# A change to a kernel

A Trainium2 kernel in raw Bass. Each change is traced through the code before it is run; then its result is given, and at the end why.

## The inputs

From the reference program:

~~~python
kernel_name = 'mk_macaron_d1_jaxref_r8_d07b52'
~~~

The reference program's inputs, by name, type and shape:

~~~text
L0_attn_x: float32 [4, 1024, 128]
L0_attn_w_qkv: float32 [128, 384]
L0_attn_w_proj: float32 [128, 128]
L0_ffn_router_w: float32 [128, 14]
L0_ffn_rms_w: float32 [14, 128]
L0_ffn_w1: float32 [14, 128, 256]
L0_ffn_w2: float32 [14, 256, 128]
L0_ffn_rms_w_s: float32 [2, 128]
L0_ffn_w1_s: float32 [2, 128, 256]
L0_ffn_w2_s: float32 [2, 256, 128]
~~~

## The kernel

This version passes the check below. Parts that the changes do not touch are left out, as marked.

~~~python
import math
from contextlib import ExitStack
import concourse.bass as bass
import numpy as np
from concourse import mybir
from concourse.alu_op_type import AluOpType as ALU
F32 = mybir.dt.float32
BF16 = mybir.dt.bfloat16
U32 = mybir.dt.uint32
I32 = mybir.dt.int32
ACT = mybir.ActivationFunctionType
AXX = mybir.AxisListType.X
P = 128
BATCH, SEQ, D = 4, 1024, 128
HEADS, DH = 16, 8
HID = 256
E_ROUTED, E_SHARED = 14, 2
EXPERTS = E_ROUTED + E_SHARED
LN_EPS, RMS_EPS, GATE_EPS = 1e-5, 1.1920929e-07, 1e-9
TILES = BATCH * SEQ // P
BT = SEQ // P
CT = 4
CHUNK = CT * P
CHUNKS = TILES // CT
HALVES = [(e, half) for e in range(E_ROUTED, EXPERTS) for half in range(2)]
NH = len(HALVES)
SHARED_OF = (NH * CHUNKS // 2, NH)
RING = 4
GROUPS = 2
GT = TILES // GROUPS
GC = CHUNKS // GROUPS
TOP_K = 2
# ... lines 33 to 66 left out
BANKS = first_pass_banks()
# ... lines 68 to 123 left out
def three_in_turn():
# ... lines 125 to 131 left out
    for b0, span, uses in ((0, FIRST_STEPS, []), *[(b, BODY_STEPS, USES) for b in range(BATCH - 1)],
                           (BATCH - 1, LAST_STEPS, USES_LAST)):
        last = span is LAST_STEPS
        for db, g, s in span:
# ... lines 136 to 138 left out
            for what in STEP_ORDER[s].split():
                if what == "b" and todo:
                    fills = [("bank", ((b0 + db) * UNITS + g + ahead) * NB + todo.pop(0))]
                elif what == "u":
# ... lines 143 to 145 left out
                for fill in fills:
                    if apart:
                        slot[fill] = 2 if fill[0] == "use" else fill[1] % 2
                    else:
                        slot[fill] = turn
                        turn = (turn + 1) % 3
                    held_by[fill] = holder[slot[fill]]
# ... lines 153 to 163 stand in the diff
NORMED_AT = 16
PROLOGUE_PAIRS = [17, 18, 19, 20, 21, 22]
DVE_PARTS = 4
STEPS_ADD_AT = [0, 1, 2, 3]
# ... lines 168 to 182 left out
LATER_CHOOSE = {(3, 4): (0, BT, 2)}
WEIGHTS_EARLY = 3
SCATTER_STEP = 0
LAST_CHUNKS = range(POOLS_LATER_CHUNKS.stop, CHUNKS)
# ... lines 187 to 194 stand in the diff
ROWS_STATS_AT = [0, 4, 5, 6]
def build(nc, x, x_rows, w_qkv, w_proj, router_w, rms_w, w1, w2, rms_w_s, w1_s, w2_s, alibi, out):
    ctx = ExitStack()
    with ctx:
        def sb(name, shape, dt=F32):
            return ctx.enter_context(nc.sbuf_tensor(name, shape, dt))
        def sem(name):
            return ctx.enter_context(nc.semaphore(name))
        xs = sb("xs", [P, TILES, D])
        w12 = sb("w12", [P, EXPERTS, 2 * HID])
# ... lines 205 to 207 left out
        rms_rows = sb("rms_rows", [EXPERTS, D])
        rms_cols = sb("rms_cols", [P, EXPERTS])
        wqkv = sb("wqkv", [P, 3 * D])
        wproj = sb("wproj", [P, D])
        ident = sb("ident", [P, P])
# ... lines 213 to 215 left out
        minus_half = sb("minus_half", [P, GT])
        ln_eps = sb("ln_eps", [P, GT])
        one = sb("one", [P, 1])
        stats = sb("stats", [P, GT, 6])
        mv = sb("mv", [P, TILES, 2])
        var_eps = sb("var_eps", [P, GT])
        rstd = sb("rstd", [P, GT])
        ms = sb("ms", [P, GT])
        rr = sb("rr", [P, TILES])
        mva = sb("mva", [P, BT, 2])
        inv_rms = sb("inv_rms", [P, TILES])
# ... lines 227 to 230 left out
        mx8 = sb("mx8", [P, GT, 8])
        ix8 = sb("ix8", [P, GT, 8], U32)
# ... lines 233 to 235 left out
        pos = [sb(f"pos{i}", [P, TOP_K, GT], U32) for i in range(GROUPS)]
# ... lines 237 to 264 left out
        lg = table(GT, E_ROUTED)
# ... lines 266 to 322 left out
        sorted_x = [nc.dram_tensor(f"sorted_x{i}", [RTILES * P, D], F32, kind="Internal").ap()
                    for i in range(GROUPS)]
        sorted_y = [nc.dram_tensor(f"sorted_y{i}", [RTILES * P, D], F32, kind="Internal").ap()
                    for i in range(GROUPS)]
# ... lines 327 to 330 left out
        banks = ctx.enter_context(nc.psum_tensor("banks", [P, 8, 512], F32))
        ps_h = [banks[:, i, :] for i in range(RING)]
        ps_y = [banks[:, 4 + i, :] for i in range(2)]
        ps_l = banks[:, 5, :]
# ... lines 335 to 343 stand in the diff
        ps_s = [banks[:, 2 * i:2 * i + 2, :] for i in range(2)]
        ps_in_turn = [banks[:, i, :] for i in (4, 5, 7)]
        ps_o = banks[:, 6, :]
        s_x = [sem(f"x_loaded{i}") for i in range(BATCH)]
        s_fill = [sem(f"sorted_filled{i}") for i in range(GROUPS)]
        s_wsh = sem("shared_weights_loaded")
        s_wrt = sem("routed_weights_loaded")
# ... lines 351 to 355 left out
        s_wready = sem("weights_ready")
        class Ffn:
            pass
        ffn = []
        for f in range(2):
# ... lines 361 to 366 stand in the diff
            o.xts = sem(f"f{f}_transposed_in_sbuf")
            o.lg = sem(f"f{f}_logits")
            o.lgs = sem(f"f{f}_logits_below_max")
# ... lines 370 to 376 left out
            o.pos = sem(f"f{f}_rows_known")
# ... lines 378 to 383 left out
            o.add = sem(f"f{f}_block_added")
            ffn.append(o)
# ... lines 386 to 419 left out
        def _(sp):
            def load_batch(b):
                sp.dma_start(xs[:, b * BT:(b + 1) * BT, :], x[:, b * BT:(b + 1) * BT, :]).then_inc(s_x[b], 16)
# ... lines 423 to 438 left out
            for dst, src in ((w1s[:, 0:E_ROUTED, :], w1.rearrange("e d f -> d e f")),
                             *[(w2s[:, 0:E_ROUTED, c, :], w2[:, c * P:(c + 1) * P, :].rearrange(
                                 "e p d -> p e d")) for c in range(2)]):
                sp.dma_start(dst, src).then_inc(s_wrt, 16)
# ... lines 443 to 524 left out
            sp.wait_ge(ffn[0].add, BLOCKS + DVE_PARTS // TOP_K)
# ... lines 526 to 544 left out
            for t in range(0, TILES, BLOCK):
                sp.wait_ge(ffn[1].add, t // BLOCK + 1)
                sp.wait_ge(ffn[1].acc, t // CT + 1)
# ... lines 548 to 550 left out
        def _(pool):
# ... lines 552 to 580 left out
            def powers(t0, n, rms):
                v = slice(t0, t0 + n)
                w = slice(0, n)
                nc.gpsimd.tensor_tensor(var_eps[:, w], (mv if rms else mva)[:, v, 1], ln_eps[:, w], ALU.add)
                pool.drain()
                nc.gpsimd.tensor_tensor(rstd[:, w], var_eps[:, w], minus_half[:, w], ALU.pow)
# ... lines 587 to 589 left out
                nc.gpsimd.tensor_tensor(ms[:, w], mv[:, v, 1], rstd[:, w], ALU.mult)
                pool.drain()
                nc.gpsimd.tensor_tensor(ms[:, w], ms[:, w], rstd[:, w], ALU.mult)
                pool.drain()
                nc.gpsimd.tensor_scalar(ms[:, w], ms[:, w], RMS_EPS, None, ALU.add)
                pool.drain()
                nc.gpsimd.tensor_tensor(rr[:, v], ms[:, w], minus_half[:, w], ALU.pow)
                pool.drain()
                nc.gpsimd.tensor_tensor(inv_rms[:, v], ms[:, w], rr[:, v], ALU.mult)
# ... lines 599 to 604 stand in the diff
                    pool.wait_ge(o.mv, b + 1)
                    powers(b * BT, BT, True)
                    chunks = range(b * BT // CT, (b + 1) * BT // CT)
                    if chunks[0] not in pools_chunks(f):
                        pool.drain().then_inc(o.rr, 1)
                        continue
                    for c in chunks:
                        for t in range(c * CT, (c + 1) * CT):
                            nc.gpsimd.tensor_scalar(xh_tile(f, t), xs[:, t, :], mv[:, t, 0:1], rr[:, t:t + 1],
                                                    ALU.subtract, ALU.mult)
                        pool.drain().then_inc(o.xh2, 1)
            def keep_pace(f, r, move):
                o = ffn[f]
                if r:
# ... lines 619 to 626 stand in the diff
                o = ffn[f]
                if first == 0:
                    pool.wait_ge(o.pos, r + 1)
                    pool.wait_ge(s_fill[r], 16 * -(-RTILES // TILES))
                for t in range(GT):
                    for k in range(TOP_K):
                        if not first <= TOP_K * t + k < end:
                            continue
                        n = MOVES * SCATTERS[GROUPS * f + r] + TOP_K * t + k
# ... lines 636 to 638 left out
                        nc.gpsimd.indirect_dma_start(
                            out=sorted_x[r], out_offset=bass.IndirectOffsetOnAxis(ap=pos[r][:, k, t:t + 1], axis=0),
                            in_=xh_tile(f, r * GT + t), in_offset=None).then_inc(s_moved[n % MOVE_SEMS], 16)
            def gather(f, r, first=0, end=MOVES):
                o = ffn[f]
# ... lines 644 to 646 left out
                for t in range(GT):
                    for k in range(TOP_K):
                        if not first <= TOP_K * t + k < end:
                            continue
                        n = MOVES * GATHERS[GROUPS * f + r] + TOP_K * t + k
                        pool.wait_ge(s_moved[n % MOVE_SEMS], 16 * (n // MOVE_SEMS))
                        nc.gpsimd.indirect_dma_start(
                            out=got_rows(f, r, k, t), out_offset=None, in_=sorted_y[r],
                            in_offset=bass.IndirectOffsetOnAxis(ap=pos[r][:, k, t:t + 1], axis=0),
# ... lines 656 to 664 left out
            def values(b):
                v = vst[:, :, :].rearrange("p t (h d) -> p t h d", d=DH)
                for jt in range(BT):
                    if not isinstance(b, int):
                        pool.wait_ge(s_pv, 2 + b * UNITS * NS - (BT - 1 - jt))
                    nc.gpsimd.tensor_tensor(vaug[:, jt, :, 0:DH], v[:, jt, :, :],
                                            one[:, :].unsqueeze(2).to_broadcast([P, HEADS, DH]),
                                            ALU.mult).then_inc(s_va, 1)
# ... lines 673 to 685 left out
            def pool_adds():
                pool.wait_ge(ffn[0].acc, CHUNKS)
                for i in range(DVE_PARTS, TOP_K * BLOCKS):
# ... lines 689 to 691 left out
                    for t in range(BLOCK * j, BLOCK * (j + 1)):
                        nc.gpsimd.tensor_scalar(got_rows(0, 1, k, t), got_rows(0, 1, k, t),
                                                gates[1][:, k, t:t + 1], None, ALU.mult)
                    pool.drain()
                    for t in range(BLOCK * j, BLOCK * (j + 1)):
                        rows = xs[:, GT + t, :]
# ... lines 698 to 704 stand in the diff
            nc.gpsimd.memset(vaug[:, :, :, DH:VW], 1.0)
            pool.drain()
            gather(0, 0, 0, GATHER_FIRST)
            norm(0)
# ... lines 709 to 713 left out
            with pool.Fori(0, BATCH - 1) as b:
                norm(b + 1)
                make_parts(b + 1, len(START) + b * len(USES), USES)
                pool.wait_ge(s_free, 2 + len(START) + b * len(USES) + [u[3] for u in USES].index("v1"))
                values(b + 1)
            ffn_norms(1, range(BATCH - 1))
            for r in range(GROUPS):
                scatter(1, r)
            for r in range(GROUPS):
                gather(1, r)
        @block.scalar
        def _(act):
            def transposed(f, i):
                o = ffn[f]
                act.wait_ge(o.xt, i - LAST_CHUNKS.start + 1 if f else i + 1)
                nc.scalar.activation(xT_homes[f][i], ps_tr(f, i), ACT.Copy).then_inc(o.xts, 1)
            def exps(f, r):
                act.wait_ge(ffn[f].lgs, r + 1)
                nc.scalar.activation(ex[:, :, :], below[:, :, :], ACT.Exp).then_inc(ffn[f].ex, 1)
            def run_ffn(f, prologue=False):
                o = ffn[f]
                shared = SHARED_OF[f]
                late, late_units = shared + ROUTED, NH * CHUNKS - shared
                def silu(n):
                    act.wait_ge(o.h, n + 1)
                    act.wait_ge(o.used, n + 1)
                    nc.scalar.activation(uu[n % RING], ps_h[n % RING], ACT.Silu).then_inc(o.u, 1)
                if f:
                    silu(0)
                    use(BATCH - 1, len(START) + (BATCH - 1) * len(USES) + len(USES_LAST), 1, "att1")
                    for n in range(1, shared):
                        silu(n)
                    for c in LAST_CHUNKS:
# ... lines 747 to 757 stand in the diff
                def bring(q):
                    act.wait_ge(o.pt, q + 1)
                    act.wait_ge(o.h, shared + q - 1)
                    nc.scalar.activation(xTp[q % 2][:, :], ps_tp[q % 2][:, 0:2 * P],
                                         ACT.Copy).then_inc(o.pe, 1)
                def pair_silu(q):
                    act.wait_ge(o.h, shared + q + 1)
                    act.wait_ge(o.used, RING + shared + q - 1)
                    nc.scalar.activation(uu[q % 2], ps_h[q % 2], ACT.Silu).then_inc(o.u, 1)
                def out_rows(q):
                    act.wait_ge(o.used, RING + shared + q + 1)
# ... lines 769 to 870 left out
        def _(dve):
            for f in range(2):
                dve.drain().then_inc(ffn[f].u, RING)
                dve.drain().then_inc(ffn[f].used, RING)
                dve.drain().then_inc(ffn[f].ye, 2)
                for i in range(2):
                    dve.drain().then_inc(ffn[f].ys[i], 16)
# ... lines 878 to 881 left out
            def scale_weights(experts):
                for e in experts:
                    nc.vector.tensor_scalar(w1s[:, e, :], w1s[:, e, :], rms_cols[:, e:e + 1], None, ALU.mult)
                dve.drain()
            def statistics(t0, n, to, means):
                for t in range(n):
                    nc.vector.bn_stats(stats[:, to % GT + t, :], xs[:, bass.ds(t0 + t, 1), :])
                dve.drain()
                for t in range(n):
                    nc.vector.bn_aggr(means[:, to + t, :], stats[:, to % GT + t, :])
            def batch_stats(f, b):
                statistics(b * BT, BT, b * BT, mv)
                dve.drain().then_inc(ffn[f].mv, 1)
            def root(dst, arg, tmp):
                nc.vector.tensor_scalar(dst.bitcast(I32), arg.bitcast(I32), -0.5, float(0x5f3759df),
                                        ALU.mult, ALU.add)
                dve.drain()
                for _ in range(3):
                    nc.vector.tensor_tensor(tmp, arg, dst, ALU.mult)
                    dve.drain()
                    nc.vector.scalar_tensor_tensor(tmp, tmp, -0.5, dst, ALU.mult, ALU.mult)
                    dve.drain()
                    nc.vector.scalar_tensor_tensor(dst, tmp, 1.5, dst, ALU.add, ALU.mult)
                    dve.drain()
            def row_scales(t0, n):
                v = slice(t0, t0 + n)
                arg, res, tmp = (roots[:, i, :, 0:n] for i in range(3))
                nc.vector.tensor_scalar(arg[:, 0, :], mv[:, v, 1], 1.0 + RMS_EPS, RMS_EPS * LN_EPS,
                                        ALU.mult, ALU.add)
                nc.vector.tensor_scalar(arg[:, 1, :], mv[:, v, 1], LN_EPS, None, ALU.add)
                dve.drain()
                root(res, arg, tmp)
                nc.vector.tensor_copy(rr[:, v], res[:, 0, :])
                nc.vector.tensor_tensor(tmp[:, 0, :], arg[:, 0, :], res[:, 0, :], ALU.mult)
                dve.drain()
# ... lines 917 to 925 stand in the diff
                dve.drain().then_inc(ffn[f].xh, 1)
            def add_part(f, r, i):
                j, k = i // TOP_K, i % TOP_K
                for s, count in moved(MOVES * GATHERS[GROUPS * f + r] + TOP_K * BLOCK * j, TOP_K * BLOCK):
                    dve.wait_ge(s, count)
                dve.drain()
                for t in range(BLOCK * j, BLOCK * (j + 1)):
                    rows = xs[:, r * GT + t, :]
                    nc.vector.scalar_tensor_tensor(rows, got_rows(f, r, k, t), gates[r][:, k, t:t + 1],
                                                   rows, ALU.mult, ALU.add)
                if k == TOP_K - 1:
                    dve.drain().then_inc(ffn[f].add, 1)
            def dispatch(f):
# ... lines 939 to 944 stand in the diff
                    nc.vector.tensor_tensor(
                        lg[:, tiles, :],
                        ps_lg(f, GC + chunks - 1).rearrange("p (r t e) -> p r t e", r=GROUPS, t=GT
                                                            )[:, 1, tiles, 0:E_ROUTED],
                        inv_rms[:, GT + first:GT + end].unsqueeze(2).to_broadcast(
                            [P, end - first, E_ROUTED]), ALU.mult)
                    dve.drain()
                    for t in range(first, end):
                        nc.vector.max(mx8[:, t, :], lg[:, t, :])
                    dve.drain()
                    for t in range(first, end):
                        nc.vector.max_index(ix8[:, t, :], mx8[:, t, :], lg[:, t, :])
                def choose(r, part):
                    inv = inv_rms[:, r * GT:(r + 1) * GT]
# ... lines 959 to 965 stand in the diff
                            inv.unsqueeze(2).to_broadcast([P, GT, E_ROUTED]), ALU.mult)
                        dve.drain()
                    if part == 0:
                        for t in range(GT // 2):
                            nc.vector.max(mx8[:, t, :], lg[:, t, :])
                    if part == 1:
                        for t in range(GT // 2, GT):
                            nc.vector.max(mx8[:, t, :], lg[:, t, :])
                        dve.drain()
                    if part == 2:
                        for t in range(GT // 2):
                            nc.vector.max_index(ix8[:, t, :], mx8[:, t, :], lg[:, t, :])
                    if part == 3:
                        for t in range(GT // 2, GT):
                            nc.vector.max_index(ix8[:, t, :], mx8[:, t, :], lg[:, t, :])
                    if part == 4:
                        dve.drain()
                        nc.vector.tensor_copy(ixf[:, :, :], ix8[:, :, 0:TOP_K])
                        dve.drain()
                        for j in range(TOP_K):
                            nc.vector.tensor_tensor(
                                hot[:, j, :, :], experts_row[:, :].unsqueeze(1).to_broadcast([P, GT, E_ROUTED]),
                                ixf[:, :, j:j + 1].to_broadcast([P, GT, E_ROUTED]), ALU.is_equal)
                        dve.drain()
                        nc.vector.tensor_tensor(chosen[:, :, :], hot[:, 0, :, :], hot[:, 1, :, :], ALU.add)
                        dve.drain().then_inc(o.cho, 1)
                        nc.vector.tensor_tensor(below[:, :, 0:E_ROUTED], lg[:, :, :],
                                                mx8[:, :, 0:1].to_broadcast([P, GT, E_ROUTED]), ALU.subtract)
                        nc.vector.tensor_tensor(below[:, :, E_ROUTED:E_ROUTED + 1], mx8[:, :, 1:2],
                                                mx8[:, :, 0:1], ALU.subtract)
                        dve.drain().then_inc(o.lgs, 1)
                def flat(a):
                    return a[:, :, :].rearrange("p e t -> p (e t)")
                def place(r, part):
# ... lines 1000 to 1033 left out
                    if part == 3:
                        nc.vector.tensor_reduce(posf[:, :, :], picked[:, :, :, :], axis=AXX, op=ALU.add)
                        dve.drain()
                        nc.vector.tensor_copy(pos[r][:, :, :], posf[:, :, :])
                        dve.drain().then_inc(o.pos, 1)
                    if part == 4:
                        nc.vector.tensor_tensor(
                            ended[:, :, :], ends[0:1, :].unsqueeze(1).to_broadcast([1, RTILES, E_ROUTED]),
                            tiles_row[:, :].unsqueeze(2).to_broadcast([1, RTILES, E_ROUTED]), ALU.is_le)
                        dve.drain()
                        nc.vector.tensor_reduce(tile_ef[:, :], ended[:, :, :], axis=AXX, op=ALU.add)
# ... lines 1045 to 1049 left out
                        nc.vector.scalar_tensor_tensor(pair_e[r][:, :], both[:, :, 1], float(EXPERTS),
                                                       both[:, :, 0], ALU.mult, ALU.add)
                        dve.drain()
                        dve.wait_ge(o.ex, r + 1)
                        nc.vector.tensor_reduce(esum[:, :], ex[:, :, 0:E_ROUTED], axis=AXX, op=ALU.add)
                        dve.drain()
                        nc.vector.scalar_tensor_tensor(esum[:, :], esum[:, :], GATE_EPS,
                                                       ex[:, :, E_ROUTED], ALU.mult, ALU.add)
                        dve.drain()
                        nc.vector.tensor_scalar(esum[:, :], esum[:, :], 1.0, 2.0, ALU.add, ALU.mult)
                        dve.drain()
                        nc.vector.reciprocal(gates[r][:, 0, :], esum[:, :])
# ... lines 1062 to 1069 stand in the diff
                def add_shared(c, n):
                    dve.drain()
                    dve.wait_ge(o.used, RING + n)
                    rows = xs[:, c * CT:(c + 1) * CT, :]
                    summed = ps_o if f == 0 and n > late else ps_y[0]
                    nc.vector.scalar_tensor_tensor(rows, summed.rearrange("p (t d) -> p t d", t=CT), 0.5,
                                                   rows, ALU.mult, ALU.add).then_inc(o.acc, 1)
                def pair_weights(q):
                    r, k = q // PAIRS, q % PAIRS
                    both = dve.value_load(pair_e[r][0:1, k:k + 1], min_val=0, max_val=EXPERTS * E_ROUTED - 1)
                    es = both % EXPERTS, both // EXPERTS
                    if q >= WEIGHTS or f == 0:
                        dve.wait_ge(o.used, RING + shared + q - WEIGHTS + 1)
                    for a in range(2):
                        last = nc.vector.tensor_copy(w12c[q % WEIGHTS][:, a:a + 1, :],
# ... lines 1085 to 1097 stand in the diff
                    link(0)
                    for q in range(WEIGHTS_EARLY):
                        pair_weights(q)
                    link(2)
                    dve.drain()
                    statistics(TILES - BT // 2, BT // 2, TILES - BT // 2, mv)
                    dve.drain()
                    row_scales(TILES - BT, BT)
                    for c in LAST_CHUNKS:
                        chunk_normed(f, c)
                    choose_tiles(BT, BT + CT, 3)
                    choose_tiles(BT + CT, GT, 4)
                    choose(1, 4)
                    add_shared(0, NH)
                    for part in range(4):
                        place(1, part)
# ... lines 1114 to 1132 stand in the diff
                for q in range(ROUTED):
                    if WEIGHTS <= q + WEIGHTS - 1 < ROUTED:
                        pair_weights(q + WEIGHTS - 1)
                    k = q - PAIRS
                    if k in ADD_AT[f]:
                        add_part(f, 0, ADD_AT[f].index(k))
                    if prologue and k in STATS_PAIRS:
                        at = STATS_PAIRS.index(k) * BT // len(STATS_PAIRS)
                        statistics(at, BT // len(STATS_PAIRS), at, mva)
                        if k == STATS_PAIRS[-1]:
                            dve.drain().then_inc(s_mv, 1)
                    if prologue and k == NORMED_AT:
                        normed(0)
                    if prologue:
                        for kind, part in PARTS_AT_PAIR.get(k, ()):
                            first_parts(kind, part)
                def late_unit(m):
                    if m >= NH and m % NH == (1 if f or m < HOLE_UNITS else 0):
                        add_shared((shared + m) // NH - 1, late + m // NH * NH)
                def finish():
                    add_shared(CHUNKS - 1, late + late_units)
# ... lines 1154 to 1156 left out
                for m in range(late_units if f else HOLE_UNITS):
                    late_unit(m)
                    if f and m in LATE_ADD_FIRST:
                        add_part(f, 0, len(ADD_AT[f]) + LATE_ADD_FIRST.index(m))
# ... lines 1161 to 1177 left out
            def reduce_bank(u, parity, n):
                pieces, half = BANKS[n]
# ... lines 1180 to 1191 left out
            def use(b, base, i, g, name, u_next):
# ... lines 1193 to 1196 left out
                if name[:-1] == "l":
                    tiles = slice(BT * int(name[-1]), BT * int(name[-1]) + BT)
# ... lines 1199 to 1218 left out
                elif name[0] == "o":
# ... lines 1220 to 1224 left out
                    nc.vector.tensor_tensor(
# ... lines 1226 to 1228 left out
                        ALU.mult).then_inc(s_free, 1)
                else:
                    rows = xs[:, bass.ds(b * BT + 4 * int(name[-1]), 4), :]
                    nc.vector.tensor_tensor(rows, ps_m.rearrange("p (t d) -> p t d", t=4), rows,
                                            ALU.add).then_inc(s_free, 1)
            def first_parts(kind, part):
                src, parts = (qf, qp) if kind == "q" else (kf, kp)
                if part == 0:
                    if kind == "q":
                        dve.wait_ge(s_alw, 16)
                    dve.wait_ge(s_free, [u[3] for u in START].index(kind + "1") + 2)
# ... lines 1240 to 1249 left out
            def steps(b0, span, uses, last=False):
                base = len(START) + b0 * len(USES)
                before = []
                for db, g, s in span:
# ... lines 1254 to 1279 left out
                    if 0 < b < BATCH - 1 and g >= 2 and s in ROWS_STATS_AT:
                        t = (b - 1) * BT + (g - 2) * BT // 2 + ROWS_STATS_AT.index(s)
                        statistics(t, 1, t, mv)
                        if (g, s) == (UNITS - 1, ROWS_STATS_AT[-1]):
                            dve.drain().then_inc(ffn[1].mv, 1)
                    if last and g == 0 and s in STATS_AT:
                        t = (b - 1) * BT + STATS_AT.index(s) * NORM_TILES
                        statistics(t, NORM_TILES, t, mv)
                        if s == STATS_AT[-1]:
                            dve.drain().then_inc(ffn[1].mv, 1)
                    if last and (g, s) == HALF_STATS_AT:
                        dve.drain()
                        statistics(TILES - BT, BT // 2, TILES - BT, mv)
                    if last:
                        for part in EARLY_CHOOSE.get((g, s), ()):
                            choose(0, part)
                        for part in EARLY_PLACE.get((g, s), ()):
                            place(0, part)
                        if (g, s) in LATER_CHOOSE:
                            choose_tiles(*LATER_CHOOSE[g, s])
# ... lines 1300 to 1308 left out
                nc.vector.tensor_copy(ap[:n, 1, :], al_rest[:n, :])
                dve.drain()
                nc.vector.tensor_tensor(ap[:n, 2, :], al_rest[:n, :], ap[:n, 1, :], ALU.subtract)
                dve.drain().then_inc(s_alp, 1)
# ... lines 1313 to 1332 stand in the diff
                    late_unit(HOLE_UNITS + UNIT_BANKS.index(n + UNITS_AHEAD))
                if n == UNIT_BANKS[-1] + 1:
                    finish()
                    dve.drain()
# ... lines 1337 to 1339 left out
            for n in range(EARLY):
                reduce_bank(1, 1, n)
            add_rest()
            steps(0, FIRST_STEPS, [])
# ... lines 1344 to 1358 stand in the diff
                if c in pools:
                    pe.wait_ge(o.xh2, c - pools.start + 1)
                else:
# ... lines 1362 to 1367 stand in the diff
                last.then_inc(o.xt, 1)
            def logits(f, c):
                if f == 0 or c in LAST_CHUNKS:
                    pe.wait_ge(ffn[f].xts, c - LAST_CHUNKS.start + 1 if f else c + 1)
                if f == 0 and c == GC:
                    pe.wait_ge(ffn[f].lgs, 1)
                for t in range(CT):
                    at = (c * CT + t) * RS
                    last = mm(ps_lg(f, c)[:, at:at + E_ROUTED], xT_homes[f][c][:, t * P:(t + 1) * P],
                              wr[:, :], start=True, stop=True)
                last.then_inc(ffn[f].lg, 1)
            def ranks(f, r):
                o = ffn[f]
# ... lines 1381 to 1386 stand in the diff
                mm(before, tri[:, :], c, start=True, stop=True)
                last = mm(of_tile, onesb[:, :], c, start=True, stop=True)
                if (f, r) != (1, 0):
                    last.then_inc(o.cnt, 1)
                return last
            def head(f):
                transposes(f, 0)
                for c in range(GC):
                    if c + 1 < GC:
                        transposes(f, c + 1)
                    logits(f, c)
            def run_ffn(f, prologue=False):
                o = ffn[f]
                xT = xT_homes[f]
                shared = SHARED_OF[f]
                late, late_units = shared + ROUTED, NH * CHUNKS - shared
                def hidden(n, x_from):
                    pe.wait_ge(o.u, n + 1)
                    e, half = HALVES[(n if n < shared else n - late) % NH]
                    mm(ps_h[n % RING], w1s[:, e, half * P:(half + 1) * P], x_from,
                       start=True, stop=True).then_inc(o.h, 1)
                def product(n):
                    m = n if n < shared else n - late + shared
                    c, (e, half) = m // NH, HALVES[m % NH]
                    if m % NH == 0 and c:
# ... lines 1412 to 1416 left out
                    for t in range(CT):
                        last = mm(into[:, t * D:(t + 1) * D],
                                  uu[n % RING][:, t * P:(t + 1) * P], w2s[:, e, half, :],
                                  start=(m % NH == 0 and t == 0), stop=(m % NH == NH - 1),
# ... lines 1421 to 1423 left out
                if f == 0:
                    pe.wait_ge(s_wready, 1)
                if f:
                    pe.wait_ge(o.pos, 1)
                def shared_unit(n):
                    if n + 2 < shared:
                        hidden(n + 2, xT[(n + 2) // NH])
                    product(n)
                if f:
                    def link(i):
                        use(0, len(START) + (BATCH - 1) * len(USES) + len(USES_LAST), i, END[i][3],
                            BATCH * UNITS - 1, 0)
# ... lines 1436 to 1440 left out
                    for n in range(shared - 1):
                        shared_unit(n)
# ... lines 1443 to 1445 left out
                        logits(f, c)
                    shared_unit(shared - 1)
                    ranks(f, 1)
# ... lines 1449 to 1462 stand in the diff
                def pair_transposes(q):
                    pe.wait_ge(o.xl[q % 2], 16 * (q // 2 + 1))
                    if q >= 2:
                        pe.wait_ge(o.pe, q - 1)
                    for t in range(2):
                        last = nc.tensor.transpose(ps_tp[q % 2][:, t * P:(t + 1) * P], xld[q % 2][:, t, :],
                                                   ident[:, :])
                    last.then_inc(o.pt, 1)
                def pair_hidden(q):
                    pe.wait_ge(o.pe, q + 1)
                    pe.wait_ge(o.w1, q + 1)
                    pe.wait_ge(o.u, RING + shared + q - 1)
                    for half in range(2):
                        for a in range(2):
                            at = (2 * half + a) * P
                            last = mm(ps_h[q % 2][:, at:at + P],
                                      w12c[q % WEIGHTS][:, a, half * P:(half + 1) * P],
                                      xTp[q % 2][:, a * P:(a + 1) * P], start=True, stop=True)
                    last.then_inc(o.h, 1)
                def pair_products(q):
                    pe.wait_ge(o.ye, q + 1)
                    pe.wait_ge(o.u, RING + shared + q + 1)
                    for a in range(2):
                        for half in range(2):
                            at = (2 * half + a) * P
                            last = mm(ps_y[q % 2][:, a * D:(a + 1) * D], uu[q % 2][:, at:at + P],
                                      w12c[q % WEIGHTS][:, a, HID + half * D:HID + (half + 1) * D],
                                      start=(half == 0), stop=(half == 1))
# ... lines 1491 to 1493 left out
                pe.wait_ge(o.cho, GROUPS)
                pe.wait_ge(o.u, RING + shared)
                pe.wait_ge(o.acc, shared // NH)
# ... lines 1497 to 1531 left out
            def first_pass(u, b, g, n):
                pieces, half = BANKS[n]
# ... lines 1534 to 1571 left out
            def use(b, base, i, name, u, g):
# ... lines 1573 to 1598 left out
                elif kind == "t":
                    pe.wait_ge(ffn[1].xh2, j + 1)
# ... lines 1601 to 1618 left out
            def steps(b0, span, uses, last=False):
                base = len(START) + b0 * len(USES)
                for db, g, s in span:
# ... lines 1622 to 1648 left out
                    if last:
                        if (g, s) in EARLY_LOGITS:
                            pe.wait_ge(s_red, 2 + BATCH * UNITS * NB)
# ... lines 1652 to 1656 left out
            pe.wait_ge(ffn[0].ye, 2 + ROUTED)
# ... lines 1658 to 1668 left out
            pe.wait_ge(ffn[0].u, RING + NH * CHUNKS + ROUTED)
# ... lines 1670 to 1675 left out
            pe.wait_ge(s_e, 2 + 2 * BATCH * UNITS * NS)
# ... lines 1677 to 1700 left out
~~~

## The check

Each version is built for the chip and then run in the instruction-level simulator with its race detector on. The run must end, and the outputs must be finite and agree with the reference within bounds. A version can fail by a data race, a semaphore race, a deadlock, NaN or inf, wrong values, a read of memory that it has not written, or a refusal by the build. The simulator fills memory that was never written with NaN and refuses most reads of bytes that still belong to an earlier tile.

## Change 1, to the kernel above

~~~diff
--- before.py
+++ after.py
@@ -153,11 +153,8 @@
                     holder[slot[fill]] = fill
     return slot, held_by
 SLOT, HELD_BY = three_in_turn()
-CHOOSE_AT = [0, 1, 2, 3, 4]
-PLACE_AT = [6, 7, 8, 9, 10]
-EXPS_AT = 6
-SCALE_FROM = 9
-RANKS_AT = 4
+EXPS_AT = 11
+RANKS_AT = 11
 ADD_AT = ([8, 9, 12, 13], [9, 10, 15, 16, 21, 22])
 GATHER_FIRST = 18
 STATS_PAIRS = [10, 14]
@@ -187,8 +184,8 @@
 assert HOLE_UNITS + len(UNIT_BANKS) == NH * CHUNKS - SHARED_OF[0]
 PARTS_AT_PAIR = {21: [("q", 0)],
                  22: [("q", 1), ("q", 2), ("q", 3), ("k", 0), ("k", 1), ("k", 2), ("k", 3)]}
-POOLS_BATCH = 2
-POOLS_CHUNKS = range(POOLS_BATCH * BT // CT, (POOLS_BATCH + 1) * BT // CT)
+POOLS_CHUNKS = range(CHUNKS, CHUNKS)
+FRONT_UNITS = 2 * NH
 STATS_AT = [7, 8, 9, 10]
 NORM_TILES = BT // len(STATS_AT)
 NORMED_IN = [3, 3, 2]
@@ -335,9 +332,11 @@
         ps_t = [banks[:, 6, :], banks[:, 4, :]]
         ps_r = banks[:, 7, :]
         def ps_lg(f, c):
-            return ps_t[0] if f and c == CHUNKS - 1 else ps_l
+            if f == 0:
+                return ps_h[3] if GC // 2 <= c < GC else ps_l
+            return ps_t[0] if c == CHUNKS - 1 else ps_l
         def ps_tr(f, c):
-            if f and c == CHUNKS - 1:
+            if c == CHUNKS - 1 or f == 0 and c == GC + 1:
                 return ps_r
             return ps_t[c % 2]
         ps_tp = [banks[:, 2 + i, :] for i in range(2)]
@@ -361,6 +360,7 @@
             o = Ffn()
             o.mv = sem(f"f{f}_stats")
             o.rr = sem(f"f{f}_rstd")
+            o.inv = sem(f"f{f}_router_factor")
             o.xh = sem(f"f{f}_normed")
             o.xh2 = sem(f"f{f}_normed_by_pool")
             o.xt = sem(f"f{f}_transposed")
@@ -599,6 +599,24 @@
                 pool.drain()
                 nc.gpsimd.tensor_tensor(rr[:, v], rr[:, v], rstd[:, w], ALU.mult)
                 pool.drain()
+            def first_scales():
+                o = ffn[0]
+                for b in range(GT // BT):
+                    v = slice(b * BT, (b + 1) * BT)
+                    pool.wait_ge(o.mv, b + 1)
+                    nc.gpsimd.tensor_scalar(var_eps[:, v], mv[:, v, 1], 1.0 + RMS_EPS, RMS_EPS * LN_EPS,
+                                            ALU.mult, ALU.add)
+                    pool.drain()
+                    nc.gpsimd.tensor_tensor(rr[:, v], var_eps[:, v], minus_half[:, v], ALU.pow)
+                    pool.drain().then_inc(o.rr, 1)
+                v = slice(0, GT)
+                nc.gpsimd.tensor_tensor(rstd[:, :], mv[:, v, 1], ln_eps[:, :], ALU.add)
+                nc.gpsimd.tensor_tensor(ms[:, :], var_eps[:, :], rr[:, v], ALU.mult)
+                pool.drain()
+                nc.gpsimd.tensor_tensor(inv_rms[:, v], rstd[:, :], minus_half[:, :], ALU.pow)
+                pool.drain()
+                nc.gpsimd.tensor_tensor(inv_rms[:, v], inv_rms[:, v], ms[:, :], ALU.mult)
+                pool.drain().then_inc(o.inv, 1)
             def ffn_norms(f, batches):
                 o = ffn[f]
                 for b in batches:
@@ -619,8 +637,6 @@
                     pool.wait_ge(o.used, RING + SHARED_OF[f] + max(0, move - 8) // 2)
                 elif f == 0 and move >= 12:
                     pool.wait_ge(o.used, RING + 2 + (move - 12) // 2)
-                elif f == 0 and move == 8:
-                    pool.wait_ge(o.lg, CHUNKS)
                 elif f and move < PACED:
                     pool.wait_ge(s_pv, 2 + (BATCH * UNITS - 1) * NS + SCATTER_STEP + move // 2)
             def scatter(f, r, first=0, end=MOVES):
@@ -698,7 +714,7 @@
                         nc.gpsimd.tensor_tensor(rows, rows, got_rows(0, 1, k, t), ALU.add)
                     pool.drain()
                 pool.drain().then_inc(s_padd, 1)
-            ffn_norms(0, range(BATCH))
+            first_scales()
             scatter(0, 0)
             scatter(0, 1)
             pool.wait_ge(s_alp, 1)
@@ -747,11 +763,13 @@
                         transposed(f, c)
                     exps(f, 1)
                 else:
+                    for n in range(FRONT_UNITS):
+                        silu(n)
+                        if n == 0:
+                            exps(f, 0)
                     for c in range(GC, CHUNKS):
                         transposed(f, c)
-                        if c == GC + 1:
-                            exps(f, 0)
-                    for n in range(shared):
+                    for n in range(FRONT_UNITS, shared):
                         silu(n)
                         if n == EXPS_AT:
                             exps(f, 1)
@@ -917,9 +935,8 @@
                 nc.vector.tensor_tensor(inv_rms[:, v], tmp[:, 0, :], res[:, 1, :], ALU.mult)
                 dve.drain()
             def chunk_normed(f, c):
-                b = c * CT // BT
-                if f == 0:
-                    dve.wait_ge(ffn[f].rr, b + 1 if b < POOLS_BATCH else b)
+                if f == 0 and c < GC:
+                    dve.wait_ge(ffn[f].rr, c * CT // BT + 1)
                 for t in range(c * CT, (c + 1) * CT):
                     nc.vector.tensor_scalar(xh_tile(f, t), xs[:, t, :], mv[:, t, 0:1], rr[:, t:t + 1],
                                             ALU.subtract, ALU.mult)
@@ -939,6 +956,22 @@
                 o = ffn[f]
                 def by_tile(a):
                     return a.rearrange("p e t -> p t e")
+                def choose_half(r, half):
+                    tiles = slice(half * GT // 2, (half + 1) * GT // 2)
+                    if r == 0:
+                        dve.wait_ge(o.inv, 1)
+                    dve.wait_ge(o.lg, CHUNKS if r else (half + 1) * GC // 2)
+                    nc.vector.tensor_tensor(
+                        lg[:, tiles, :],
+                        ps_lg(f, r * GC + half * GC // 2).rearrange("p (r t e) -> p r t e", r=GROUPS, t=GT)[:, r, tiles, 0:E_ROUTED],
+                        inv_rms[:, r * GT + tiles.start:r * GT + tiles.stop].unsqueeze(2).to_broadcast(
+                            [P, GT // 2, E_ROUTED]), ALU.mult)
+                    dve.drain()
+                    for t in range(tiles.start, tiles.stop):
+                        nc.vector.max(mx8[:, t, :], lg[:, t, :])
+                    dve.drain()
+                    for t in range(tiles.start, tiles.stop):
+                        nc.vector.max_index(ix8[:, t, :], mx8[:, t, :], lg[:, t, :])
                 def choose_tiles(first, end, chunks):
                     tiles = slice(first, end)
                     dve.wait_ge(o.lg, chunks)
@@ -959,7 +992,7 @@
                     if part == 0 and (f, r) == (1, 0):
                         dve.drain()
                     elif part == 0:
-                        dve.wait_ge(o.lg, GC if f else (r + 1) * GC)
+                        dve.wait_ge(o.lg, GC)
                         nc.vector.tensor_tensor(
                             lg[:, :, :],
                             ps_l.rearrange("p (r t e) -> p r t e", r=GROUPS, t=GT)[:, r, :, 0:E_ROUTED],
@@ -1062,8 +1095,8 @@
                         dve.drain()
                         nc.vector.tensor_tensor(gates[r][:, 1, :], gates[r][:, 0, :], ex[:, :, E_ROUTED],
                                                 ALU.mult)
-                return choose, place, choose_tiles
-            def run_ffn(f, choose, place, choose_tiles, prologue=False):
+                return choose, place, choose_half, choose_tiles
+            def run_ffn(f, choose, place, choose_half, choose_tiles, prologue=False):
                 o = ffn[f]
                 shared = SHARED_OF[f]
                 late, late_units = shared + ROUTED, NH * CHUNKS - shared
@@ -1085,13 +1118,29 @@
                                                      w12[:, bass.ds(es[a], 1), :])
                     last.then_inc(o.w1, 1)
                 if f == 0:
-                    for part in range(5):
-                        choose(0, part)
+                    for half in range(2):
+                        choose_half(0, half)
+                    choose(0, 4)
                     for part in range(5):
                         place(0, part)
-                    for c in range(POOLS_CHUNKS.stop, CHUNKS):
+                    add_shared(0, NH)
+                    for b in range(GT // BT, BATCH):
+                        dve.wait_ge(s_x[b], 16)
+                        statistics(b * BT, BT, b * BT, mv)
+                    dve.drain()
+                    row_scales(GT, GT)
+                    for c in range(GC, CHUNKS):
                         chunk_normed(f, c)
+                    add_shared(1, 2 * NH)
+                    for half in range(2):
+                        choose_half(1, half)
+                    choose(1, 4)
+                    add_shared(2, 3 * NH)
+                    for part in range(5):
+                        place(1, part)
                     bias_parts()
+                    dve.wait_ge(s_wrt, 48)
+                    scale_weights(range(E_ROUTED))
                 if f:
                     def link(i):
                         use(BATCH - 1, len(START) + (BATCH - 1) * len(USES) + len(USES_LAST), i, 0, END[i][3], None)
@@ -1114,19 +1163,6 @@
                     for q in range(WEIGHTS_EARLY, WEIGHTS):
                         pair_weights(q)
                     place(1, 4)
-                if f == 0:
-                    for n in range(shared):
-                        for part in range(5):
-                            if n == CHOOSE_AT[part]:
-                                choose(1, part)
-                        if n in PLACE_AT:
-                            place(1, PLACE_AT.index(n))
-                        if n == SCALE_FROM:
-                            dve.wait_ge(s_wrt, 48)
-                        if n >= SCALE_FROM:
-                            scale_weights(range(2 * (n - SCALE_FROM), min(2 * (n - SCALE_FROM + 1), E_ROUTED)))
-                        if n % NH == 0 and n // NH > 0:
-                            add_shared(n // NH - 1, (n // NH) * NH)
                     add_shared(shared // NH - 1, shared)
                     for q in range(WEIGHTS):
                         pair_weights(q)
@@ -1313,20 +1349,17 @@
             for b in range(GT // BT):
                 dve.wait_ge(s_x[b], 16)
                 batch_stats(0, b)
+            for c in range(GC):
+                chunk_normed(0, c)
             dve.wait_ge(s_rmsT, 1)
             dve.wait_ge(s_wsh, 16 * 6)
-            nc.vector.tensor_copy(rms_cols[:, :], ps_t[0][:, 0:EXPERTS])
+            nc.vector.tensor_copy(rms_cols[:, :], ps_h[0][:, 0:EXPERTS])
             dve.drain()
             scale_weights(range(E_ROUTED, EXPERTS))
             dve.drain().then_inc(s_wready, 1)
-            for b in range(GT // BT, BATCH):
-                for c in range(GC // 2):
-                    chunk_normed(0, (b - GT // BT) * GC // 2 + c)
-                dve.wait_ge(s_x[b], 16)
-                batch_stats(0, b)
             dve.wait_ge(s_c, 1)
             late_unit, finish, add_rest = run_ffn(0, *dispatch(0), True)
-            choose, place, choose_tiles = dispatch(1)
+            choose, place, choose_half, choose_tiles = dispatch(1)
             for n in range(NB):
                 reduce_bank(0, 0, n)
                 if n + UNITS_AHEAD in UNIT_BANKS:
@@ -1344,15 +1377,14 @@
             for b in range(BATCH - 1):
                 steps(b, BODY_STEPS, USES)
             steps(BATCH - 1, LAST_STEPS, USES_LAST, True)
-            run_ffn(1, choose, place, choose_tiles)
+            run_ffn(1, choose, place, choose_half, choose_tiles)
         @block.tensor
         def _(pe):
             mm = nc.tensor.matmul
             pe.wait_ge(s_id, 1)
             pe.wait_ge(s_wsh, 16 * 6)
-            nc.tensor.transpose(ps_t[0][:, 0:EXPERTS], rms_rows[:, :], ident[0:EXPERTS, 0:EXPERTS]
+            nc.tensor.transpose(ps_h[0][:, 0:EXPERTS], rms_rows[:, :], ident[0:EXPERTS, 0:EXPERTS]
                                 ).then_inc(s_rmsT, 1)
-            pe.wait_ge(s_wready, 1)
             def transposes(f, c):
                 o = ffn[f]
                 pools = pools_chunks(f)
@@ -1362,6 +1394,8 @@
                     pe.wait_ge(o.xh, c + 1 if c < pools.start else c + 1 - len(pools))
                 if f == 0 and c >= 2:
                     pe.wait_ge(o.xts, c - 1)
+                if f == 0 and c == GC + 1:
+                    pe.wait_ge(o.pos, 1)
                 for t in range(CT):
                     last = nc.tensor.transpose(ps_tr(f, c)[:, t * P:(t + 1) * P],
                                                xh_tile(f, c * CT + t), ident[:, :])
@@ -1381,6 +1415,8 @@
                 pe.wait_ge(o.cho, r + 1)
                 if r:
                     pe.wait_ge(o.pos, r)
+                    if f == 0:
+                        pe.wait_ge(o.xts, CHUNKS)
                 c = chosen[:, :, :].rearrange("p t e -> p e t")
                 w = E_ROUTED * GT
                 before, of_tile = (ps_r[:, at:at + w].rearrange("p (e t) -> p e t", t=GT) for at in (0, 256))
@@ -1449,14 +1485,16 @@
                 else:
                     for n in range(2):
                         hidden(n, xT[n // NH])
+                    for n in range(FRONT_UNITS):
+                        shared_unit(n)
+                        if n == 0:
+                            ranks(f, 0)
                     for c in range(GC, CHUNKS):
                         transposes(f, c)
-                        if c == GC + 1:
-                            ranks(f, 0)
                         if c > GC:
                             logits(f, c - 1)
                     logits(f, CHUNKS - 1)
-                    for n in range(shared):
+                    for n in range(FRONT_UNITS, shared):
                         shared_unit(n)
                         if n == RANKS_AT:
                             ranks(f, 1)
~~~

### Trace

1. The diff in order.
 - Constants: `CHOOSE_AT`, `PLACE_AT` and `SCALE_FROM` go; `EXPS_AT` and `RANKS_AT` become 11; `POOLS_CHUNKS` is `range(8, 8)`; `FRONT_UNITS` is 8.
 - PSUM: `ps_lg(0, 2..3)` moves to bank 3; `ps_tr(0, 5)` and `ps_tr(0, 7)` move to bank 7.
 - Semaphore `o.inv` is added.
 - Pool: `first_scales` replaces `ffn_norms(0, ...)`, touching `var_eps`, `rr`, `rstd`, `ms`, `inv_rms`; the wait for `o.lg` at move 8 goes.
 - Scalar: silu 0..7 and `exps(f, 0)` come before transposed chunks 4..7.
 - Vector: `choose_half` is added, the first half is reordered, the statistics of batches 2 and 3 come later, `row_scales(GT, GT)` is added, and the weights are scaled in one block.
 - Tensor: the rms transpose goes to bank 0, the early `s_wready` wait goes, eight units run before chunk 4, and waits on `o.pos` and `o.xts` are added.

2. Names and counts. GT=16, GC=4, NH=4, `shared`=16. With `pools.start`=8, `transposes` waits `o.xh` for c+1, and `chunk_normed` gives eight increments. `dispatch` returns four functions and both calls take four, with `True` landing in `prologue`. The counts agree.

3. First statistics. Vector increments `o.mv` twice. Pool waits for 1 and 2, writes `rr` for 0..7 and 8..15, and increments `o.rr` after each drain. Vector's chunks 0..3 wait for 1, 1, 2, 2. Pool's slices reach 16, which is the declared width of `var_eps`, `minus_half`, `rstd` and `ms`. The initialisation of the constants is left out.

4. Is the arithmetic right and ordered? Pool forms a=var(1+R)+R·eps, `rr`=a^-0.5, `ms`=a·rr, and `inv_rms`=(var+eps)^-0.5·ms. `row_scales` computes the same value. Each dependent pair has a drain between. `choose_half(0, 0)` waits `o.inv`, which also orders Pool's reads of `mv` and `rr` before later Vector writes. This closes.

5. Is bank 0 safe for the rms transpose? Vector copies it and drains into `s_wready`. The head writes only banks 6, 4, 5 and 3. `hidden(0)`, the first other bank 0 writer, follows `pe.wait_ge(s_wready, 1)` in `run_ffn`. The router reads `wr` after `s_wsh` at 96; whether that load is in this semaphore is left out.

6. Logits in bank 3. Chunks 0, 1 write bank 5 at columns 0..127, and chunks 2, 3 write bank 3 at 128..255 (RS=16 from the read view). `choose_half(0, 0)` waits `o.lg`≥2 and reads tiles 0..7 from bank 5. Half 1 waits for 4 and reads tiles 8..15 of bank 3. The next bank 3 writer is `hidden(3)` in `shared_unit(1)`. Before it, Tensor runs `ranks(f, 0)`, which waits `o.cho`≥1, incremented after that read. The Trainium skill's PSUM page says two engines on one bank and quadrant collide even at different addresses; here Vector reads bank 5 while Tensor writes bank 3, so the banks differ.

7. First cycle of engines. Tensor: `hidden(0)`, `hidden(1)`, `hidden(2)`, `product(0)`, `ranks(0)`. Scalar does silu(0), then waits `o.lgs`≥1 from `choose(0, 4)`. Vector needs logits 0..3 and `o.inv` only, so it gets there. `place(0, 4)` waits `o.ex`≥1, which follows silu(0). `product(0)` reuses bank 4 after chunk 3's transpose; `logits(0, 3)` already waited `o.xts`≥4. No cycle.

8. Middle. `product(4)` needs the first accumulate (its wait is left out); Vector supplies it in `add_shared(0, 4)`, which waits `o.used`≥8, products 0..3. Tensor then runs units 5..7 and reaches chunk 4. Vector normalises chunks 4..7 before `add_shared(1, 8)`, whose wait for 12 is met by product 7. `hidden(9)` waits `o.u`≥10, met by silu(5). Scalar's silu(7) needs h 8, already issued. The order is acyclic.

9. Bank 7. Ranks 0 sit there while Vector places; chunk 5 waits `o.pos`≥1, incremented after part 3. Part 4's printed operands are in SBUF. Chunk 6 goes to bank 6 after `o.xts`≥5; chunk 7 to bank 7 after `o.xts`≥6, so chunk 5 has been copied. `ranks(0, 1)` waits `o.xts`≥8 and `o.cho`≥2. Bank 4 is never touched by chunks 5 and 7, so the running sum in `ps_y[0]` survives.

10. Bank 5 for group 1. `logits(0, 4)` waits `o.lgs`≥1, after both group 0 reads. Both halves of `choose_half(1, ...)` wait for `o.lg` at 8, when no later logits write of this FFN is pending. This closes.

11. End of the shared part. Vector runs `choose(1, 4)`, then `add_shared(2, 12)` waiting `o.used`≥16, product 11. Tensor runs `ranks(0, 1)` after unit 11; Scalar runs `exps(0, 1)` after silu(11). `product(12)` needs accumulate 3, given before `place(1, ...)`. `below`, `ex` and `chosen` are rewritten only after `place(0)` waited on the counts and `o.ex`.

12. `row_scales(GT, GT)`: the slice is `roots[:, i, :, 0:16]`, while the printed later call uses 8. The declaration of `roots` is left out, so nothing printed shows it too narrow; `stats` and `ms` are GT wide. `stats` rows 0..7 and 8..15 are used for batches 2 and 3, with drains. `rr` and `inv_rms` are written at 16..31, apart from Pool's half.

13. Removed waits. The move 8 wait covered no operand of `scatter(0, 0)`: its source tiles 0..15 and `pos[0]` precede `o.pos`. Pool's pacing peaks at `o.used`≥15, product 10, which needs nothing from Pool after `first_scales`. `ffn[0].mv` now stops at 2; printed waiters need at most 2. Any SP wait on it is left out.

14. Scaling the routed weights now waits `s_wrt`≥48 once, scales all fourteen and drains before `pair_weights`. `bias_parts` still raises `s_alp`, which Pool needs only after its scatters. No cycle.

15. Weighing. The riskiest new access is the logits in `ps_h[3]`, closed by `pe.wait_ge(o.cho, r + 1)` before `hidden(3)`. What remains open is the unseen width of `roots` and unseen waiters on the old counts. The printed lines forecast a pass.

Verdict before the run: it passes the check (chance of passing: 82 in 100).

### Result

The version deadlocked.

~~~text
DeadlockException: Deadlock detected!
simulate(): machine quiescent with 5 timeline(s) still parked — deadlock:
  Core 0: PE waits for DVE, DVE waits for PE.
  The program has branches, so an instruction said to be still to come may never run.
  Core 0: PE is stuck at I-9706 (EventSemaphore, just before kernel.py:1506): f0_shared_added (Sem127) is 3 and must be >= 4. DVE I-5914 (TensorScalarPtr, kernel.py:1108) would add 1, but comes 363 instructions after I-16866, where DVE is stuck; 3 more instructions would add to it.
  Core 0: DVE is stuck at I-16866 (FusedRegOps, just before kernel.py:1117): f0_act_used (Sem126) is 20 and must be >= 21. PE I-9735 (Matmult, kernel.py:1526) would add 1, but comes 22 instructions after I-9706, where PE is stuck; 61 more instructions would add to it.
  Core 0: SP is stuck at I-90 (DMACopy, kernel.py:508): f0_pair_transposed (Sem133) is 0 and must be >= 1. PE I-9708 (Matmult, kernel.py:1506) would add 1, but comes 2 instructions after I-9706, where PE is stuck; 45 more instructions would add to it.
  Core 0: ACT is stuck at I-1974 (EventSemaphore, just before kernel.py:779): f0_pair_transposed (Sem133) is 0 and must be >= 1. PE I-9708 (Matmult, kernel.py:1506) would add 1, but comes 2 instructions after I-9706, where PE is stuck; 45 more instructions would add to it.
  Core 0: PL is stuck at I-733 (RegisterMove, just before kernel.py:655): f0_act_used (Sem126) is 20 and must be >= 21. PE I-9735 (Matmult, kernel.py:1526) would add 1, but comes 22 instructions after I-9706, where PE is stuck; 61 more instructions would add to it.
~~~

## Trying a fix

Tensor is stuck before its first pair transpose: `pe.wait_ge(o.acc, shared // NH)` needs 4 and `f0_shared_added` is 3. Vector has passed the place of the fourth addition and is stuck in `pair_weights(q)`: `f0_act_used` is 20 and 4+16+q-WEIGHTS+1 is 21 only at q = WEIGHTS, so it is already at pair 1 of the `ROUTED` loop. The change deleted the second `if f == 0:` header together with its unit loop, but kept `add_shared(shared // NH - 1, shared)` and the `WEIGHTS` loop. At their old indentation those lines now belong to `if f:`. FFN 0 therefore skips accumulate 4 and its first weight copies, while FFN 1 would run both a second time. The header must return before these lines, after the routed weights are scaled; moving the addition alone would leave the copies misplaced. The other printed blocks keep their headers.

~~~diff
--- before.py
+++ after.py
@@ -1164,4 +1164,5 @@
                         pair_weights(q)
                     place(1, 4)
+                if f == 0:
                     add_shared(shared // NH - 1, shared)
                     for q in range(WEIGHTS):
~~~

FFN 0 gives accumulate 4 after `o.used` reaches 20, which product 15 has supplied, so Tensor passes its wait for 4. The first weight copies need at most 20 and precede pair 0. FFN 1 loses the repeated addition and copies, which restores its counts. No space or semaphore is added. The remaining risk is a later race or a changed count in left-out lines that the deadlock hid; the earlier stages already ran, so a pass is likely. Chance of passing: 86 in 100.

The patched version passed the check.

The run confirms that the restored `if f == 0:` clears the deadlock, and the check found no second fault behind it; the patched version was not run on a chip. The patch cures the fault: FFN 0 regains its fourth addition and first weight copies, and FFN 1 no longer repeats them. It adds no wait and gives up no part of the change. The printed code shows no other place to mend.

## Why change 1 failed

The deciding rule comes from the code: two in-order queues deadlock when each waits for an increment placed behind the other's wait. Before the change, the guard deleted with the unit loop kept the fourth addition and the first weight copies on FFN 0's path. A chip should hang too (not run), since the Trainium skill's page on debugging hangs lists unsatisfiable semaphore waits as a cause.

The trace in hindsight. Step 11 went wrong. It ended the shared part at `add_shared(2, 12)` and never looked for a fourth add. Step 14 is right that the scaling comes before `pair_weights` on FFN 0's path, but it did not ask whether the first `WEIGHTS` calls still run there. Step 2 compared the `o.xh` counts and the function signatures, but not the adds against `shared // NH`, so its closing "The counts agree" is false. Step 15 is false where it leaves open only the width of `roots` and unseen waiters, and where it says that the printed lines forecast a pass: the displaced lines and Tensor's wait for four adds are both printed.

Step 13 is also false in saying that Pool's pacing peaks at 15. That number fits the `elif f == 0 and move >= 12` line. The wait printed above it starts from `RING + SHARED_OF[f]`, already 20, and the message shows Pool waiting for 21. Step 13 listed removed waits without tracing which guard left with the deleted block.

To carry over. When a change deletes a block that begins with a guard but keeps its last statements, find the guard that now encloses them. Then count each semaphore's increments per pass against the waits that remain.
